# A change to a kernel

A Trainium2 kernel in raw Bass. Each change is traced through the code before it is run; then its result is given, and at the end why.

## The inputs

From the reference program:

~~~python
kernel_name = 'mk_conv_preact_d2_conv_nhwc64_81653b'
_drawn_inputs = setup_inputs
def setup_inputs(seed: int = 0):
    np.random.seed(seed)
    _w = jnp.asarray
    def _rec_inputs():
        import jax
        import jax.numpy as jnp
        _gk = jax.random.key(seed)
        x = -0.000125 + 0.9999 * jax.random.normal(jax.random.fold_in(_gk, 1), (8, 256, 256, 64), jnp.float32)
        return x
    x = _rec_inputs()
    def _L0_conv_setup():
        import jax, jax.numpy as jnp
        import numpy as np
        B, H, W, C = (8, 256, 256, 64)
        M1, M2 = (32, 32)
        SCALE = 1.0 / (C * C)
        def _compl_mul2d(inp, weights):
            return jnp.einsum('bxyi,ioxy->bxyo', inp, weights)
        key = jax.random.key(seed)
        ku, k1, k2, k3, k4 = jax.random.split(key, 5)
        u = jax.random.normal(ku, (B, H, W, C), dtype=jnp.float32)
        wshape = (C, C, M1, M2)
        w_pos_r = SCALE * jax.random.normal(k1, wshape, dtype=jnp.float32)
        w_pos_i = SCALE * jax.random.normal(k2, wshape, dtype=jnp.float32)
        w_neg_r = SCALE * jax.random.normal(k3, wshape, dtype=jnp.float32)
        w_neg_i = SCALE * jax.random.normal(k4, wshape, dtype=jnp.float32)
        return {'u': u, 'w_pos_r': w_pos_r, 'w_pos_i': w_pos_i, 'w_neg_r': w_neg_r, 'w_neg_i': w_neg_i}
    _L0_conv_all = _L0_conv_setup()
    _L0_conv_in = {k: v for k, v in _L0_conv_all.items() if k in ('w_pos_r', 'w_pos_i', 'w_neg_r', 'w_neg_i', )}
    del _L0_conv_all
    def _L1_conv_setup():
        import jax, jax.numpy as jnp
        import numpy as np
        from jax import lax
        N, H, W, C_IN = (16, 112, 112, 64)
        C_OUT, KSIZE, STRIDE, PAD = (64, 3, 1, 1)
        key = jax.random.key(seed)
        kx, kw = jax.random.split(key)
        x = jax.random.normal(kx, (N, H, W, C_IN), dtype=jnp.float32)
        fan_in = KSIZE * KSIZE * C_IN
        fan_out = KSIZE * KSIZE * C_OUT
        std = np.sqrt(2.0 / (fan_in + fan_out)).astype(np.float32)
        kernels = jax.random.normal(kw, (C_OUT, KSIZE, KSIZE, C_IN), dtype=jnp.float32) * std
        return {'x': x, 'kernels': kernels, 'mode': 0}
    _L1_conv_all = _L1_conv_setup()
    _L1_conv_in = {k: v for k, v in _L1_conv_all.items() if k in ('kernels', )}
    del _L1_conv_all
    return {
        "x": x,
        "L0_conv_w_pos_r": _L0_conv_in["w_pos_r"],
        "L0_conv_w_pos_i": _L0_conv_in["w_pos_i"],
        "L0_conv_w_neg_r": _L0_conv_in["w_neg_r"],
        "L0_conv_w_neg_i": _L0_conv_in["w_neg_i"],
        "L1_conv_kernels": _L1_conv_in["kernels"],
    }
def setup_inputs(seed=0):
    import zlib
    import numpy as np
    out = dict(_drawn_inputs(seed))
    spreads = {}
    factors = {'L0_conv_w_pos_r': 64.0,
     'L0_conv_w_pos_i': 64.0,
     'L0_conv_w_neg_r': 64.0,
     'L0_conv_w_neg_i': 64.0}
    for name, (base, spread) in spreads.items():
        noise = np.random.default_rng([zlib.crc32(name.encode()), seed]).standard_normal(out[name].shape)
        drawn = base * np.exp(spread * noise) if base else spread * noise
        out[name] = jnp.asarray(drawn.astype(out[name].dtype))
    for name, factor in factors.items():
        out[name] = (out[name] * factor).astype(out[name].dtype)
    return out
~~~

## The kernel

This version passes the check below. Parts that the changes do not touch are left out, as marked.

~~~python
import numpy as np
import concourse.bass as bass
from concourse import mybir
from contextlib import ExitStack
F32 = mybir.dt.float32
F32R = mybir.dt.float32r
F16 = mybir.dt.float16
ALU = mybir.AluOpType
ACT = mybir.ActivationFunctionType
AX = mybir.AxisListType
P = 128
B, H, W, C = 8, 256, 256, 64
NKX, NKY = 64, 32
NPIX = H * W
GRP = 2
NORM = float(GRP * NPIX)
EPS = 1e-5
RC = 16
CPI = H // RC
NCH = B * CPI
GIVEN = 1
KC = 4
MC = KC * NKY
WSCALE = 8192.0
CW = {}
_at = 0
for _name, _n in (("fw", 2 * 64), ("fh", 4 * 128), ("eh", 512), ("fi", 256), ("ident", 128),
                  ("pair_re", 128), ("pair_all", 128), ("diag2", 64), ("diag_top", 64), ("sgn", 1), ("part_weights", 11)):
    CW[_name] = (_at, _at + _n)
    _at += _n
NCONST = _at
def constants():
    cst = np.zeros((P, NCONST), np.float64)
    def put(name, a):
        cst[:, CW[name][0]:CW[name][1]] = np.asarray(a).reshape(P, -1)
# ... lines 36 to 52 left out
    put("fi", np.concatenate([f, f], 0))
    put("ident", np.eye(P))
    k, m = np.arange(P)[:, None], np.arange(P)[None, :]
    same = (k % C) // GRP == (m % C) // GRP
# ... lines 57 to 65 left out
    def __init__(self, eng, sem, before, steps):
        self.eng, self.sem, self.before, self.steps, self.n = eng, sem, before, steps, 0
    def __call__(self, ins):
        self.start(ins)
        self.settle()
    def start(self, ins):
        self.n += 1
        ins.then_inc(self.sem, 1)
    def settle(self):
        self.eng.wait_ge(self.sem, self.before + self.n)
    def end(self):
        assert self.n == self.steps, self.n
def program(nc, x, w_pos_r, w_pos_i, w_neg_r, w_neg_i, ker, cst_in, out):
    modes_x = nc.dram_tensor("modes_x", [B, P, NKX * NKY], F32, kind="Internal").ap()
    modes_o = nc.dram_tensor("modes_o", [2, B, NKX, NKY * C], F32, kind="Internal").ap()
    with ExitStack() as ctx:
        sb = lambda name, shape, dt=F32: ctx.enter_context(nc.sbuf_tensor(name, shape, dt))
        sem = lambda name: ctx.enter_context(nc.semaphore(name))
        ps = ctx.enter_context(nc.psum_tensor("ps", [P, 8, 512], F32))
        cst = sb("cst", [P, NCONST])
        con = lambda name: cst[:, CW[name][0]:CW[name][1]]
        ident = con("ident")
        ones = sb("ones", [P, P])
        halves = sb("halves", [P, P])
# ... lines 90 to 97 left out
        with ExitStack() as ctx_am:
            room = ctx_am.enter_context(nc.sbuf_tensor("room", [P, 2 * C * MC], F32))
            w_first = [ctx_am.enter_context(nc.semaphore(f"w_in{u}")) for u in range(2)]
            phase_a(nc, x, (w_pos_r, w_pos_i), modes_x, ps, con, cst_in[0:1, 0:8], ident, ones, mean0, dev0, room, w_first)
            phase_m(nc, (w_pos_r, w_pos_i), (w_neg_r, w_neg_i), modes_x, modes_o, ps, con, cst_in[0:1, 0:8], dev0, room, w_first)
        phase_b(nc, x, out, modes_x, modes_o, ps, con, cst_in[0:1, 0:8], ident, ones, halves, taps, w_sq, mean0, dev0, fi_hi, fi_lo)
def setup(nc, cst_in, ker, ps, cst, con, ones, halves, taps, w_sq, fi_hi, fi_lo):
    with ExitStack() as ctx:
        kw = ctx.enter_context(nc.sbuf_tensor("kw", [C, 9, 2, C], F32))
        w_part = ctx.enter_context(nc.sbuf_tensor("w_part", [P, 1], F32))
        w_junk = ctx.enter_context(nc.sbuf_tensor("w_junk", [P, 3 * 4 * C], F32))
        raw = ctx.enter_context(nc.sbuf_tensor("raw_taps", [P, 3, 4 * C], F32))
        sem = lambda name: ctx.enter_context(nc.semaphore(name))
        consts_in, kernels_in, filled, turned, squared, summed, split = map(
            sem, ("consts_in", "kernels_in", "filled", "turned", "w_squared", "w_summed", "fi_split"))
        block = ctx.enter_context(nc.Block())
        @block.sync
        def _(sync):
            sync.dma_start(cst[:, :], cst_in).then_inc(consts_in, 16)
            for r in range(2):
                sync.dma_start(kw[:, :, r, :], ker.rearrange("o y x i -> o (y x) i")).then_inc(kernels_in, 16)
        @block.tensor
        def _(pe):
            pe.wait_ge(consts_in, 16)
            pe.wait_ge(kernels_in, 32)
            ident64 = con("ident")[0:C, 0:C]
            for tap in range(9):
                last = nc.tensor.transpose(ps[:, tap // 8, (tap % 8) * C:(tap % 8 + 1) * C],
                                           kw[:, tap, :, :].rearrange("o r i -> o (r i)"), ident64)
            last.then_inc(turned, 1)
            pe.wait_ge(squared, 1)
            pe.wait_ge(filled, 2)
            nc.tensor.matmul(ps[:, 2, 0:1], halves[:, :], w_part[:, :], start=True, stop=True).then_inc(summed, 1)
        @block.vector
        def _(dve):
            nc.vector.memset(ones[:, :], 1.0).then_inc(filled, 1)
            nc.vector.memset(halves[:, :], 0.5).then_inc(filled, 1)
            nc.vector.memset(raw[:, :, :], 0.0).then_inc(filled, 1)
            dve.wait_ge(filled, 3)
            dve.wait_ge(turned, 1)
            for dx in range(3):
                for r in range(2):
                    for q in range(r, r + 3):
                        tap = (r + 2 - q) * 3 + dx
                        last = nc.vector.tensor_copy(raw[C * r:C * r + C, dx, C * q:C * q + C],
                                                     ps[C * r:C * r + C, tap // 8, (tap % 8) * C:(tap % 8 + 1) * C])
            last.then_inc(filled, 1)
            dve.wait_ge(filled, 4)
            flat = raw[:, :, :].rearrange("p a e -> p (a e)")
            nc.vector.scalar_tensor_tensor(w_junk[:, :], flat, 1.0, flat, ALU.mult, ALU.mult,
                                           accum_out=w_part[:, :]).then_inc(squared, 1)
            part = lambda i: taps[:, i, :, :].rearrange("p q o -> p (q o)")
            nc.vector.tensor_copy(part(0), raw[:, 0, :])
            nc.vector.tensor_copy(part(1), raw[:, 2, :]).then_inc(squared, 1)
            dve.wait_ge(squared, 2)
            nc.vector.tensor_tensor(raw[:, 0, :], raw[:, 0, :], raw[:, 2, :], ALU.add).then_inc(filled, 1)
            dve.wait_ge(filled, 5)
            nc.vector.tensor_scalar(raw[:, 0, :], raw[:, 0, :], 0.5, None, ALU.mult).then_inc(filled, 1)
            dve.wait_ge(filled, 6)
            nc.vector.scalar_tensor_tensor(part(2), raw[:, 1, :], 0.5, raw[:, 0, :], ALU.mult, ALU.add)
            nc.vector.scalar_tensor_tensor(part(3), raw[:, 1, :], 0.5, raw[:, 0, :], ALU.mult, ALU.subtract)
            dve.wait_ge(consts_in, 16)
            nc.vector.tensor_copy(fi_hi[:, :], con("fi")).then_inc(split, 1)
            dve.wait_ge(split, 1)
            nc.vector.tensor_tensor(fi_lo[:, :], con("fi"), fi_hi[:, :].bitcast(F32), ALU.subtract)
            dve.wait_ge(summed, 1)
            nc.vector.tensor_copy(w_sq[:, :], ps[:, 2, 0:1])
def weight_pairs(w_pair):
    return [w.rearrange("i o (m k) y -> m i o (k y)", k=2 * KC) for w in w_pair]
def phase_a(nc, x, w_pos, modes_x, ps, con, con_in, ident, ones, mean0, dev0, room, w_first):
    NX = 8
    CB = 4
    CG = 16
    KB = 8
    NTR, NHG, NKB = C // CB, C // CG, NKY // KB
    FIRST = 2
    POOL_ADDS = (4, 6, 9, 11, 14)
    DVE_SUMS = tuple(n for n in range(CPI) if n != FIRST and n not in POOL_ADDS)
    NDS, NPA = len(DVE_SUMS), len(POOL_ADDS)
    HDFT_AT = (1, 3, 6, 9)
    TURN_AT = (10, 11, 12, 13)
    SUMS_AT = 15
    RED_AT = 1
    x_v = x.rearrange("b (n r) (p j) c -> (b n) p r (j c)", r=RC, j=2)
    with ExitStack() as ctx:
        sb = lambda name, shape, dt=F32: ctx.enter_context(nc.sbuf_tensor(name, shape, dt))
        sem = lambda name: ctx.enter_context(nc.semaphore(name))
        xt = room[:, :].rearrange("p (u r e) -> p u r e", u=NX, r=RC)
        sq = sb("a_sq", [P, 3, RC * 2 * C])
        acc = sb("a_acc", [P, RC * 2 * C])
        gw = sb("a_gw", [P, C, P])
        gh = sb("a_gh", [P, C, P])
        xh = sb("a_xh", [P, NKY, C])
        xc = sb("a_xc", [P, NKX, NKY])
        red = sb("a_red", [P, NDS + 1, C // GRP])
        tot = sb("a_tot", [P, C // GRP])
        red4 = sb("a_red4", [P, 2, C // GRP, GRP])
        tmp = sb("a_tmp", [P, 20])
        seed = sb("a_seed", [1, 8])
        x_in = [sem(f"x_in{u}") for u in range(NX)]
        dft_done, dft_evac = sem("dft_done"), sem("dft_evac")
        sq_done, sq_summed, sq_pool_added = sem("sq_done"), sem("sq_summed"), sem("sq_pool_added")
        acc_summed, totalled = sem("acc_summed"), sem("totalled")
        turned, gh_even, gh_odd = sem("gw_turned"), sem("gh_even"), sem("gh_odd")
        hdft_done, xh_evac = sem("hdft_done"), sem("xh_evac")
        mode_turned, xc_evac = sem("mode_turned"), sem("xc_evac")
        red_ready, sums_done, stats_step = sem("red_ready"), sem("sums_done"), sem("stats_step")
        xc_ready, xc_stored = sem("xc_ready"), sem("xc_stored")
        block = ctx.enter_context(nc.Block())
        STATS = 6
        fw = con("fw").rearrange("p (j k) -> p j k", j=2)
        fh = con("fh").rearrange("p (g f k) -> p g f k", g=2, f=2)
        @block.sync
        def _(sync):
            def load(n, u):
                for half in (slice(0, RC // 2), slice(RC // 2, RC)):
                    sync.dma_start(xt[:, u, half, :], x_v[n][:, half]).then_inc(x_in[u], 16)
            for u in range(NX):
                load(u, u)
            with sync.Fori(0, NCH // NX - 1) as t:
                for u in range(NX):
                    sync.wait_ge(dft_done, t * NX + (u + 1))
                    sync.wait_ge(sq_done, t * NX + (u + 1))
                    load(t * NX + (u + NX), u)
            sync.wait_ge(dft_done, NCH)
            sync.wait_ge(sq_done, NCH)
            first = room[:, :].rearrange("p (o m) -> p o m", o=C)
            sync.dma_start(first[0:C, :, :], weight_pairs(w_pos)[0][0]).then_inc(w_first[0], 16)
        @block.tensor
        def _(pe):
            def over_h(b, q):
                pe.wait_ge(gh_even, b * (NTR // 2) + NTR // 2)
                pe.wait_ge(gh_odd, b * (NTR // 2) + NTR // 2)
                pe.wait_ge(xh_evac, b * NHG + (q + 1))
                pe.wait_ge(xc_ready, b + GIVEN)
                for n, (g, f) in enumerate(((0, 0), (0, 1), (1, 0), (1, 1))):
                    lo = 64 * g + 32 * f
                    last = nc.tensor.matmul(ps[:, 6 + q % 2, :], fh[:, g, f, :],
                                            gh[:, CG * q:CG * (q + 1), lo:lo + NKY], start=(n == 0), stop=(n == 3))
                last.then_inc(hdft_done, 1)
            def turn_modes(b, q):
                pe.wait_ge(xh_evac, b * NHG + (NHG + 2))
                pe.wait_ge(xc_evac, b * NKB + (q + 1))
                for i in range(KB // 2):
                    ky = KB * q + 2 * i
                    last = nc.tensor.transpose(ps[:, 2 + q % 2, i * P:(i + 1) * P],
                                               xh[:, ky:ky + 2, :].rearrange("p y c -> p (y c)"), ident)
                last.then_inc(mode_turned, 1)
            def sums(b):
                pe.wait_ge(xc_evac, b * NKB + (NKB + 2))
                pe.wait_ge(red_ready, b + 1 + GIVEN)
                nc.tensor.matmul(ps[:, 6, 0:1], red4[:, :, :, :].rearrange("p a g e -> p (a g e)"),
                                 ones[:, 0:1], start=True, stop=True)
                nc.tensor.matmul(ps[:, 6, 1:2], con("pair_re"), xc[:, 0, 0:1],
                                 start=True, stop=True).then_inc(sums_done, 1)
            def rest(b, n):
                if n in HDFT_AT:
                    over_h(b, HDFT_AT.index(n))
                if n in TURN_AT:
                    turn_modes(b, TURN_AT.index(n))
                if n == SUMS_AT:
                    sums(b)
            def image(b, first=False):
                for n in range(CPI):
                    pe.wait_ge(x_in[n % NX], (b * (CPI // NX) + n // NX) * 32 + 32)
                    pe.wait_ge(dft_evac, b * CPI + (n + 1))
                    for j in range(2):
                        for g in range(2):
                            last = nc.tensor.matmul(ps[64 * g:64 * g + 64, n % 2, :], fw[:, j, :],
                                                    xt[:, n % NX, 8 * g:8 * g + 8, C * j:C * j + C],
                                                    start=(j == 0), stop=(j == 1))
                    last.then_inc(dft_done, 1)
                    if not first:
                        rest(b - 1, n)
                pe.wait_ge(dft_evac, b * CPI + (CPI + 2))
                for q in range(NTR):
                    if q >= 4:
                        pe.wait_ge((gh_even, gh_odd)[q % 2], b * (NTR // 2) + ((q - 4) // 2 + 1))
                    for i in range(CB):
                        last = nc.tensor.transpose(ps[:, 2 + q % 4, i * P:(i + 1) * P], gw[:, CB * q + i, :], ident)
                    last.then_inc(turned, 1)
            image(0, first=True)
            with pe.Fori(1, B) as b:
                image(b)
            for n in range(CPI):
                rest(B - 1, n)
        @block.scalar
        def _(act):
            def take_modes(b, q):
                if q == 0:
                    act.wait_ge(xc_stored, b * 16 + 16)
                act.wait_ge(mode_turned, b * NKB + (q + 1) + GIVEN)
                bank = ps[:, 2 + q % 2, :].rearrange("p (y f k) -> p f k y", y=KB // 2, f=2)
                for f in range(2):
                    for e in range(2):
                        last = nc.scalar.activation(xc[C * f:C * f + C, :, KB * q + e:KB * (q + 1):2],
                                                    bank[C * e:C * e + C, f, :, :], ACT.Copy)
                last.then_inc(xc_evac, 1)
            def image(b, first=False):
                for n in range(CPI):
                    act.wait_ge(x_in[n % NX], (b * (CPI // NX) + n // NX) * 32 + 32)
                    if n == FIRST:
                        act.wait_ge(acc_summed, b + GIVEN)
                        to = acc[:, :]
                    elif n in POOL_ADDS:
                        act.wait_ge(sq_pool_added, b * NPA + POOL_ADDS.index(n) + GIVEN)
                        to = sq[:, 2, :]
                    else:
                        k = DVE_SUMS.index(n)
                        if not first or k >= 2:
                            act.wait_ge(sq_summed, b * NDS + (k - 1) + GIVEN)
                        to = sq[:, k % 2, :]
                    nc.scalar.activation(to, xt[:, n % NX, :, :].rearrange("p r e -> p (r e)"),
                                         ACT.Square).then_inc(sq_done, 1)
                    if not first and n - 1 in TURN_AT:
                        take_modes(b - 1, TURN_AT.index(n - 1))
                act.wait_ge(hdft_done, b * NHG + GIVEN)
                for q in range(0, NTR, 2):
                    act.wait_ge(turned, b * NTR + (q + 1) + GIVEN)
                    nc.scalar.activation(gh[:, CB * q:CB * (q + 1), :].rearrange("p c k -> p (c k)"),
                                         ps[:, 2 + q % 4, :], ACT.Copy).then_inc(gh_even, 1)
            image(0, first=True)
            with act.Fori(1, B) as b:
                image(b)
            act.wait_ge(dft_done, NCH)
            act.wait_ge(sq_done, NCH)
            first = room[:, :].rearrange("p (o m) -> p o m", o=C)
            act.dma_start(first[C:P, :, :], weight_pairs(w_pos)[1][0]).then_inc(w_first[0], 16)
            for q in range(NKB):
                take_modes(B - 1, q)
        @block.vector
        def _(dve):
            def sum_chunk(b, n):
                if n in DVE_SUMS:
                    k = DVE_SUMS.index(n)
                    dve.wait_ge(sq_done, b * CPI + (n + 1))
                    if k == 0:
                        dve.wait_ge(totalled, b + GIVEN)
                    nc.vector.tensor_reduce(red[:, k, :], sq[:, k % 2, :].rearrange("p (m g e) -> p g m e", g=C // GRP, e=GRP),
                                            AX.XY, ALU.add).then_inc(sq_summed, 1)
            def sum_acc(b):
                dve.wait_ge(sq_pool_added, b * NPA + NPA + GIVEN)
                nc.vector.tensor_reduce(red[:, NDS, :], acc[:, :].rearrange("p (m g e) -> p g m e", g=C // GRP, e=GRP),
                                        AX.XY, ALU.add).then_inc(acc_summed, 1)
            def group(b):
                dve.wait_ge(acc_summed, b + 1 + GIVEN)
                dve.wait_ge(sq_summed, b * NDS + NDS + GIVEN)
                dve.wait_ge(sums_done, b + GIVEN)
                nc.vector.tensor_reduce(tot[:, :], red[:, :, :].rearrange("p n g -> p g n"), AX.X, ALU.add).then_inc(totalled, 1)
                dve.wait_ge(totalled, b + 1 + GIVEN)
                for a in range(2):
                    last = nc.vector.tensor_copy(red4[:, a, :, :], tot[:, :].unsqueeze(2).broadcast_to([P, C // GRP, GRP]))
                last.then_inc(red_ready, 1)
            def take_h(b, q):
                if q == 0:
                    dve.wait_ge(mode_turned, b * NKB + GIVEN)
                dve.wait_ge(hdft_done, b * NHG + (q + 1) + GIVEN)
                nc.vector.tensor_copy(xh[:, :, CG * q:CG * (q + 1)],
                                      ps[:, 6 + q % 2, :].rearrange("p (c y) -> p y c", c=CG)).then_inc(xh_evac, 1)
            def stats(b):
                dve.wait_ge(sums_done, b + 1 + GIVEN)
                step = Chain(dve, stats_step, b * STATS, STATS)
                step(nc.vector.tensor_copy(tmp[:, 0:2], ps[:, 6, 0:2]))
                step(nc.vector.tensor_scalar(mean0[:, bass.ds(b, 1)], tmp[:, 1:2], 1.0 / NORM, None, ALU.mult))
                step(nc.vector.tensor_tensor(tmp[:, 2:3], tmp[:, 1:2], mean0[:, bass.ds(b, 1)], ALU.mult))
                step(nc.vector.tensor_tensor(dev0[:, bass.ds(b, 1)], tmp[:, 0:1], tmp[:, 2:3], ALU.subtract))
                step(nc.vector.tensor_scalar(tmp[:, 3:4], mean0[:, bass.ds(b, 1)], float(-NPIX), None, ALU.mult))
                step(nc.vector.tensor_tensor(xc[0:C, 0, 0:1], xc[0:C, 0, 0:1], tmp[0:C, 3:4], ALU.add))
                step.end()
                nc.vector.memset(tmp[:, 2:3], 0.0).then_inc(xc_ready, 1)
            def rest(b, n):
                if n == RED_AT:
                    sum_acc(b)
                    group(b)
                if n - 1 in HDFT_AT:
                    take_h(b, HDFT_AT.index(n - 1))
            def image(b, first=False):
                dve.wait_ge(turned, b * NTR + GIVEN)
                for n in range(CPI):
                    dve.wait_ge(dft_done, b * CPI + (n + 1))
                    nc.vector.tensor_copy(gw[:, :, 8 * n:8 * n + 8],
                                          ps[:, n % 2, :].rearrange("p (r c) -> p c r", c=C)).then_inc(dft_evac, 1)
                    if not first:
                        rest(b - 1, n)
                    if 1 <= n:
                        sum_chunk(b, n - 1)
                dve.wait_ge(hdft_done, b * NHG + GIVEN)
                for q in range(1, NTR, 2):
                    dve.wait_ge(turned, b * NTR + (q + 1) + GIVEN)
                    nc.vector.tensor_copy(gh[:, CB * q:CB * (q + 1), :].rearrange("p c k -> p (c k)"),
                                          ps[:, 2 + q % 4, :]).then_inc(gh_odd, 1)
                sum_chunk(b, CPI - 1)
                if not first:
                    stats(b - 1)
            for i, (s, given) in enumerate(((dft_evac, 2), (xh_evac, 2), (xc_evac, 2), (sq_summed, GIVEN),
                                            (sq_pool_added, GIVEN), (acc_summed, GIVEN), (totalled, GIVEN),
                                            (hdft_done, GIVEN), (turned, GIVEN), (sums_done, GIVEN), (mode_turned, GIVEN),
                                            (red_ready, GIVEN), (xc_ready, GIVEN))):
                nc.vector.memset(tmp[:, 4 + i:5 + i], 0.0).then_inc(s, given)
            image(0, first=True)
            with dve.Fori(1, B) as b:
                image(b)
            for n in range(CPI):
                rest(B - 1, n)
            stats(B - 1)
        @block.gpsimd
        def _(pool):
            def adds(b):
                for k, n in enumerate(POOL_ADDS):
                    pool.wait_ge(sq_done, b * CPI + (n + 1))
                    pool.wait_ge(sq_pool_added, b * NPA + k + GIVEN)
                    nc.gpsimd.tensor_tensor(acc[:, :], acc[:, :], sq[:, 2, :], ALU.add).then_inc(sq_pool_added, 1)
            def store(b):
                pool.wait_ge(xc_ready, b + 1 + GIVEN)
                pool.dma_start(modes_x[b], xc[:, :, :].rearrange("p k y -> p (k y)")).then_inc(xc_stored, 16)
            pool.dma_start(seed[:, :], con_in).then_inc(xc_stored, 16)
            adds(0)
            with pool.Fori(1, B) as b:
                adds(b)
                store(b - 1)
            store(B - 1)
            pool.wait_ge(xc_stored, B * 16 + 16)
def phase_m(nc, w_pos, w_neg, modes_x, modes_o, ps, con, con_in, dev0, room, w_first):
    NM = NKX // KC
    NW = 4
    TQ = 4
    KT = NKY // TQ
    with ExitStack() as ctx:
        sb = lambda name, shape, dt=F32: ctx.enter_context(nc.sbuf_tensor(name, shape, dt))
        sem = lambda name: ctx.enter_context(nc.semaphore(name))
        wt_rest = sb("m_w", [P, C, 2 * MC])
        wt = [room[:, :].rearrange("p (o m) -> p o m", o=C), wt_rest[:, :, :]]
        xs = sb("m_x", [P, 2, B, MC])
        st = sb("m_s", [P, 2, MC, 4 * B])
        ot = sb("m_o", [P, 2, KC, KT * C])
        seed = sb("m_seed", [1, 2, 8])
        rstd = sb("m_rstd", [P, 6, B])
        w_in = w_first
        xs_in = [sem(f"xs_in{u}") for u in range(2)]
        s_ready, o_done, o_evac, norm_step = sem("s_ready"), sem("o_done"), sem("o_evac"), sem("norm_step")
        var_ready, sqrt_done = sem("m_var_ready"), sem("m_sqrt_done")
        o_stored = [sem(f"o_stored{u}") for u in range(2)]
        block = ctx.enter_context(nc.Block())
        xs_v = modes_x.rearrange("b p (m e) -> m p b e", e=MC)
        w_v = [weight_pairs(pair) for pair in (w_pos, w_neg)]
        o_v = modes_o.rearrange("q b (m k) (t e) -> m t (q b) k e", k=KC, t=TQ)
        NJ = NM // 2
        HALF = NJ // 2
        def part_of(j, ri):
            return wt[j % 2][C * ri:C * ri + C, :, :], w_v[j // HALF][ri][j % HALF]
        @block.sync
        def _(sync):
            for j in range(1, NJ):
                if j >= 2:
                    sync.wait_ge(o_done, (2 * j - 3) * KC + (2 * KC + GIVEN))
                sync.dma_start(*part_of(j, 0)).then_inc(w_in[j % 2], 16)
        @block.tensor
        def _(pe):
            with pe.Fori(0, NM // NW) as t:
                for w in range(NW):
                    u = w % 2
                    if w % 2 == 0:
                        pe.wait_ge(w_in[w // 2], t * 32 + 32)
                    pe.wait_ge(s_ready, t * NW + (w + 1))
                    for k in range(KC):
                        pe.wait_ge(o_evac, t * (NW * KC) + (KC * w + k + 1))
                        for i in range(KT):
                            for tq in range(TQ):
                                mode = k * NKY + tq * KT + i
                                last = nc.tensor.matmul(ps[32 * tq:32 * tq + 32, KC * u + k, C * i:C * i + C],
                                                        st[:, u, mode, :], wt[w // 2][:, :, MC * u + mode], start=True, stop=True)
                        last.then_inc(o_done, 1)
        @block.vector
        def _(dve):
            nc.vector.memset(rstd[:, 5, 0:1], 0.0).then_inc(o_done, KC + GIVEN)
            nc.vector.memset(rstd[:, 5, 1:2], 0.0).then_inc(o_evac, 8)
            step = Chain(dve, norm_step, 0, 9)
            step(nc.vector.memset(st[:, :, :, 2 * B:], 0.0))
            step(nc.vector.tensor_scalar(rstd[:, 3, :], dev0[:, :], 1.0 / NORM, 0.0, ALU.mult, ALU.max))
            step(nc.vector.tensor_scalar(rstd[:, 3, :], rstd[:, 3, :], EPS, None, ALU.add))
            nc.vector.memset(rstd[:, 5, 0:1], 0.0).then_inc(var_ready, 1)
            dve.wait_ge(sqrt_done, 1)
            step(nc.vector.reciprocal(rstd[:, 0, :], rstd[:, 4, :]))
            step(nc.vector.tensor_tensor(rstd[:, 0, :], rstd[:, 0, :], rstd[:, 3, :], ALU.mult))
            step(nc.vector.tensor_tensor(rstd[:, 0, :], rstd[:, 0, :], rstd[:, 4, :], ALU.add))
            step(nc.vector.tensor_scalar(rstd[:, 5, :], rstd[:, 0, :], 0.5, None, ALU.mult))
            step(nc.vector.reciprocal(rstd[:, 0, :], rstd[:, 5, :]))
            step(nc.vector.tensor_scalar(rstd[:, 1, :], rstd[:, 0, :], con("sgn"), None, ALU.mult))
            step.end()
            with dve.Fori(0, NM // 2) as t:
                for u in range(2):
                    dve.wait_ge(xs_in[u], t * 16 + 16)
                    dve.wait_ge(o_done, t * (2 * KC) + KC * u + GIVEN)
                    cols = lambda q: st[:, u, :, q * B:(q + 1) * B].rearrange("p m b -> p b m")
                    scale = lambda row: rstd[:, row, :].unsqueeze(2).broadcast_to([P, B, MC])
                    nc.vector.tensor_tensor(cols(0), xs[:, u, :, :], scale(1), ALU.mult)
                    nc.vector.tensor_tensor(cols(1)[C:P], xs[0:C, u, :, :], scale(0)[0:C], ALU.mult)
                    nc.vector.tensor_tensor(cols(1)[0:C], xs[C:P, u, :, :], scale(0)[C:P], ALU.mult).then_inc(s_ready, 1)
        @block.scalar
        def _(act):
            act.dma_start(*part_of(1, 1)).then_inc(w_in[1], 16)
            act.wait_ge(var_ready, 1)
            nc.scalar.activation(rstd[:, 4, :], rstd[:, 3, :], ACT.Sqrt).then_inc(sqrt_done, 1)
            for n in range(NM):
                u = n % 2
                act.wait_ge(o_stored[u], n // 2 * 64 + 16)
                for k in range(KC):
                    act.wait_ge(o_done, KC * n + (k + 1 + KC) + GIVEN)
                    nc.scalar.activation(ot[:, u, k, :], ps[:, KC * u + k, :], ACT.Copy).then_inc(o_evac, 1)
                if u == 1 and n // 2 + 2 < NJ:
                    act.dma_start(*part_of(n // 2 + 2, 1)).then_inc(w_in[n // 2 % 2], 16)
        @block.gpsimd
        def _(pool):
            def load_x(n):
                pool.dma_start(xs[:, n % 2, :, :], xs_v[n]).then_inc(xs_in[n % 2], 16)
            def store(n):
                u = n % 2
                pool.wait_ge(o_evac, KC * n + (KC + 8))
                for tq in range(TQ):
                    pool.dma_start(o_v[n, tq], ot[32 * tq:32 * tq + 2 * B, u, :, :]).then_inc(o_stored[u], 16)
            for u in range(2):
                load_x(u)
            for u in range(2):
                pool.dma_start(seed[:, u, :], con_in).then_inc(o_stored[u], 16)
            for n in range(NM):
                if n + 2 < NM:
                    pool.wait_ge(s_ready, n + 1)
                    load_x(n + 2)
                store(n)
            for u in range(2):
                pool.wait_ge(o_stored[u], NM // 2 * 64 + 16)
def phase_b(nc, x, out, modes_x, modes_o, ps, con, con_in, ident, ones, halves, taps, w_sq, mean0, dev0, fi_hi, fi_lo):
    RB = 8
    NB = H // RB
    NBLK = B * NB
    OB = 2
    NY = H // 4
    NG = B * NY
    NXC = H // RC
    XU = 3
    RING = 16
    ZW = W + 2
    PH = P
    PARTS = (2, 3, 0, 1)
    NP = len(PARTS)
    NV = NP - 1
    NOT = NKY // 8
    NHB = 8
    NTB = 2 * NHB
    CT = C // (2 * NHB)
    HH = H // 2
    NF = 3
# ... lines 550 to 552 left out
    with ExitStack() as ctx:
        sb = lambda name, shape, dt=F32: ctx.enter_context(nc.sbuf_tensor(name, shape, dt))
        sem = lambda name: ctx.enter_context(nc.semaphore(name))
# ... lines 556 to 593 left out
        YG = 8
        YE = 2
        SLOT = 4
        CG = NP + 1
        STEPS = 30
        banks_at = lambda k: [g for g in (2 * k + NF, 2 * k + NF + 1) if g < NG]
        TB0 = 6
        t_slot = lambda bn, hf, q: q % TB0 if bn == 0 and hf == 0 else q % 2
        LOAD_XM, LOAD_OM, TURN = (0, 5), (2, 3), (8, 9, 10, 11)
        GROUP, NORMS, ROOT_SD, ROOT_FRO, HIGH_W = 15, 18, 18, 20, 29
        PIECES_AT = (9, 10, 11, 12, 13, 14, 16, 17, 19, 28, 29, 30, 31)
        T_LATER = 20
        def t_bank_at(k):
            b, kb = divmod(k, NB)
            if kb < NHB:
                return b, 1, kb
            if T_LATER <= kb < T_LATER + NHB and b + 1 < B:
                return b + 1, 0, kb - T_LATER
            return None
        def next_image_at(k, whens):
            b, kb = divmod(k, NB)
            return whens.index(kb) if b + 1 < B and kb in whens else None
        @block.sync
        def _(sync):
            def load_x(m):
                for j in range(2):
                    sync.dma_start(xt[:, m % XU, j, :, :], x_v[m // NXC, m % NXC][:, j]).then_inc(x_in[m % XU], 16)
            for u in range(OB):
                sync.dma_start(seed[:, u, :], con_in).then_inc(out_stored[u], 16)
            sync.wait_ge(om_in, 32)
            for m in range(XU):
                load_x(m)
            for k in range(NBLK):
                if k % 2 == 0 and k // 2 + XU < B * NXC:
                    sync.wait_ge(y_done, 2 * k + 4 + YG)
                    load_x(k // 2 + XU)
                sync.wait_ge(out_evac, NV * (k + 1) + NV)
                sync.dma_start(out_v[k // NB, k % NB], ob[:, k % OB, :, :]).then_inc(out_stored[k % OB], 16)
            for u in range(OB):
                sync.wait_ge(out_stored[u], NBLK // OB * 16 + 16)
        @block.tensor
        def _(pe):
            def turn_modes(bn, q):
                if q == 0:
                    pe.wait_ge(om_in, bn * 32 + 32)
                    pe.wait_ge(t_lo, bn * NTB + GIVEN)
                if q >= 2:
                    pe.wait_ge(squares_done, bn * NOT + (q - 1))
                for i in range(4):
                    ky = 8 * q + 2 * i
                    last = nc.tensor.transpose(ps[:, S0 + q % 2, i * P:(i + 1) * P],
                                               om[bn % 2][:, ky:ky + 2, :].rearrange("p y c -> p (y c)"), ident)
                last.then_inc(oc_turned, 1)
            def group_sums(bn):
                pe.wait_ge(part_ready, bn + 1 + GIVEN)
                pe.wait_ge(squares_done, bn * NOT + NOT)
                nc.tensor.matmul(ps[:, S0, 0:1], con("pair_all"), col["part"], start=True, stop=True)
                nc.tensor.matmul(ps[:, S0, 1:2], con("pair_re"), col["dc"], start=True, stop=True).then_inc(group_done, 1)
            def norm_sums(bn):
                pe.wait_ge(var_ready, bn + 1)
                nc.tensor.matmul(ps[:, S0, 2:3], halves[:, :], col["var"], start=True, stop=True).then_inc(sig_done, 1)
                pe.wait_ge(mean_ready, bn + 1)
                nc.tensor.matmul(ps[:, S0 + 1, 0:C], ones[:, :], diag[:, :], start=True, stop=True).then_inc(mrow_done, 1)
            def t_bank(bn, hf, q):
                if hf == 0 and q == 0:
                    pe.wait_ge(om_fixed, bn + 1)
                    pe.wait_ge(fro_ready, bn + 1)
                first = bn == 0 and hf == 0
                if first and q >= TB0:
                    pe.wait_ge(t_lo, q - TB0 + 1 + GIVEN)
                if not first and (hf == 1 or q >= 2):
                    pe.wait_ge(t_lo, bn * NTB + (hf * NHB + q - 1) + GIVEN)
                for i in range(CT):
                    for half in range(2):
                        c = CT * q + i + half * (C // 2)
                        for f in range(2):
                            lo = 64 * half + 32 * f
                            last = nc.tensor.matmul(ps[lo:lo + NKY, S0 + t_slot(bn, hf, q), i * HH:(i + 1) * HH],
                                                    om[bn % 2][:, :, c], eh[:, f, hf * HH:(hf + 1) * HH],
                                                    start=True, stop=True)
                last.then_inc(t_done, 1)
            def y_pixels(g):
# ... lines 676 to 681 left out
                for k in range(2):
                    r = (g % 4) * 4 + 2 * k
                    for jj in range(2):
                        j = 1 - jj
                        nc.tensor.matmul(ps[:, bank, k * W + jj * P:k * W + (jj + 1) * P],
                                         xt[:, m % XU, j, r:r + 2, :].rearrange("p r c -> p (r c)"), ident, is_transpose=True,
                                         start=(k == 0 and jj == 0), stop=False, skip_group_check=True)
            def y_waves(g):
                b, n = divmod(g, NY)
# ... lines 691 to 693 left out
                for k in range(2):
                    r = 4 * n + 2 * k
                    for f in (fi_hi, fi_lo):
                        last = nc.tensor.matmul(ps[:, bank, k * W:(k + 1) * W],
                                                th[:, r:r + 2, :].rearrange("p r c -> p (r c)"), f[:, :],
                                                start=False, stop=(f is fi_lo and k == 1), skip_group_check=True)
                last.then_inc(y_done, 1)
            def product(k, i):
# ... lines 702 to 710 left out
                pairs = range(4 * kb - (0 if first_block else 1), 4 * kb + (4 if last_block else 5))
                pairs = sorted(pairs, key=lambda q: not 4 * kb <= q < 4 * kb + 4)
                part = PARTS[i]
                n, total = 0, 3 * len(pairs)
                for z, w in ((zh, wh[b % 2]), (zl, wh[b % 2]), (zh, wl[b % 2])):
                    for pair in pairs:
                        row = 2 * pair - 1 - RB * kb
                        q0, q1 = max(0, -row), min(4, RB - row)
                        last = nc.tensor.matmul(
                            ps[:, CV + i, (row + q0) * C:(row + q1) * C],
                            z[:, pair % RING, part, :],
# ... lines 722 to 734 left out
            for k in range(NBLK):
# ... lines 736 to 740 left out
                late = k % NB == T_LATER
                if t_bank_at(k) and not late:
                    t_bank(*t_bank_at(k))
                for i in range(NP):
                    product(k, i)
                    if i == 1:
                        turn = next_image_at(k, TURN)
                        if turn is not None:
                            turn_modes(b + 1, turn)
                        if next_image_at(k, (GROUP,)) is not None:
                            group_sums(b + 1)
                        if next_image_at(k, (NORMS,)) is not None:
                            norm_sums(b + 1)
                        if t_bank_at(k) and late:
                            t_bank(*t_bank_at(k))
        def z_slot(t, g):
            return t[:, (2 * g) % RING:(2 * g) % RING + 2, :, :].rearrange("p k v e -> p (k v e)")
        def v_slot(g):
            return vb[:, g % 4, :, :, :].rearrange("p k v e -> p (k v e)")
        @block.scalar
        def _(act):
            def load_om(bn, ri):
                if bn >= 2:
                    act.wait_ge(t_done, (bn - 1) * NTB + GIVEN)
                act.dma_start(om[bn % 2][NKX * ri:NKX * ri + NKX, :, :].rearrange("p y o -> p (y o)"),
                              modes_o[ri, bn]).then_inc(om_in, 16)
            def load_xm(bn, piece):
                act.wait_ge(part_ready, bn + GIVEN)
                rows = slice(NKX // 2 * piece, NKX // 2 * (piece + 1))
                act.dma_start(xm[:, rows, :].rearrange("p k y -> p (k y)"),
                              modes_x[bn].rearrange("p (k y) -> p k y", y=NKY)[:, rows, :].rearrange("p k y -> p (k y)")).then_inc(xm_in, 16)
            def take_modes(bn, q):
                if q == 0:
                    act.wait_ge(part_ready, bn + GIVEN)
                act.wait_ge(oc_turned, bn * NOT + (q + 1))
                bank = ps[:, S0 + q % 2, :].rearrange("p (y f k) -> p f k y", y=4, f=2)
                for f in range(2):
                    last = nc.scalar.activation(oc[C * f:C * f + C, :, 8 * q:8 * q + 8:2], bank[0:C, f, :, :], ACT.Copy)
                if bn > 0:
                    for f in range(2):
                        last = nc.scalar.activation(oc[C * f:C * f + C, :, 8 * q + 1:8 * q + 8:2], bank[C:P, f, :, :], ACT.Copy)
                last.then_inc(oc_evac, 1)
                act.wait_ge(oc_evac, bn * NOT + (q + 1))
                if bn == 0:
                    act.wait_ge(oc_first, q + 1)
                acc = terms[:, bn % 2, q:q + 1]
                if q == 0:
                    rest = ps[0:C, S0, P:]
                    nc.scalar.activation(rest, rest, ACT.Square, accum_out=acc[0:C])
                    low, acc = ps[C:P, S0, :], acc[C:P]
                else:
                    low = ps[:, S0 + q % 2, :]
                nc.scalar.activation(low, low, ACT.Square, accum_out=acc).then_inc(squares_done, 1)
            def root_sd(bn):
                act.wait_ge(var_ready, bn + 1)
                nc.scalar.activation(col["sd"], col["var"], ACT.Sqrt).then_inc(sd_ready, 1)
            def root_fro(bn):
                act.wait_ge(fro_ready, bn + 1)
                nc.scalar.activation(col["froot"], col["fro"], ACT.Sqrt).then_inc(froot_ready, 1)
            def high_weights(bn):
                act.wait_ge(f_ready, bn + 1)
                nc.scalar.activation(wh[bn % 2][:, :, :, :], taps[:, :, :, :], ACT.Copy, scale=col["f"]).then_inc(next_wh_ready, 1)
                if bn > 0:
                    act.wait_ge(next_ready, bn)
                for r in range(2):
                    half = slice(C * r, C * r + C)
                    last = nc.scalar.activation(wc[half, :, :], taps[half, 2:4, 1 + r, :], ACT.Copy, scale=col["f"][half])
                last.then_inc(wc_made, 1)
            def t_high(bn, hf, q):
                if q == 0 and bn > 0:
                    act.wait_ge(y_done, (bn - 1) * NY + (hf + 1) * (NY // 2) + YG)
                act.wait_ge(t_done, bn * NTB + (hf * NHB + q + 1) + GIVEN)
                for half in range(2):
                    c = CT * q + half * (C // 2)
                    last = nc.scalar.activation(
                        th[64 * half:64 * half + 64, hf * HH:(hf + 1) * HH, c:c + CT],
                        ps[64 * half:64 * half + 64, S0 + t_slot(bn, hf, q), :].rearrange("p (c h) -> p h c", c=CT),
                        ACT.Copy)
                last.then_inc(t_hi, 1)
            def take_y(g):
                act.wait_ge(y_done, g + 1 + YG)
                act.wait_ge(v_diff, g - 1 + SLOT)
                nc.scalar.activation(yb[:, g % 2, :, 1:1 + W], ps[:, Y0 + g % 2, :].rearrange("p (k w) -> p k w", k=2),
                                     ACT.Copy).then_inc(y_evac, 1)
            def high(g, k):
                for s in (v_sum, v_diff):
                    act.wait_ge(s, g + 1 + SLOT)
                if k > 0:
                    act.wait_ge(conv_done, (k - 1) * NP + CG)
                if g % NY == 0:
                    act.wait_ge(f_ready, g // NY + 1)
                nc.scalar.activation(z_slot(zh, g), v_slot(g), ACT.Copy, scale=of("rstd", g // NY)).then_inc(z_hi, 1)
            def take_m1(k):
                act.wait_ge(conv_done, NP * k + 1 + CG)
                act.wait_ge(out_evac, NV * k + 1)
                nc.scalar.activation(m1[:, :], ps[:, CV, :], ACT.Copy, scale=of("inv_f", k // NB)).then_inc(m1_evac, 1)
            for ri in range(2):
                load_om(0, ri)
# ... lines 839 to 853 left out
            for k in range(NBLK):
# ... lines 855 to 862 left out
                piece = next_image_at(k, LOAD_XM)
                if piece is not None:
                    load_xm(b + 1, piece)
                ri = next_image_at(k, LOAD_OM)
                if ri is not None:
                    load_om(b + 1, ri)
                turn = next_image_at(k, TURN)
                if turn is not None:
                    take_modes(b + 1, turn)
                if next_image_at(k, (ROOT_SD,)) is not None:
                    root_sd(b + 1)
                if next_image_at(k, (ROOT_FRO,)) is not None:
                    root_fro(b + 1)
                if next_image_at(k, (HIGH_W,)) is not None:
                    high_weights(b + 1)
        @block.vector
        def _(dve):
            v = nc.vector
            def take_first_modes(q):
                dve.wait_ge(oc_turned, q + 1)
                bank = ps[:, S0 + q % 2, :].rearrange("p (y f k) -> p f k y", y=4, f=2)
                for f in range(2):
                    last = v.tensor_copy(oc[C * f:C * f + C, :, 8 * q + 1:8 * q + 8:2], bank[C:P, f, :, :])
                last.then_inc(oc_first, 1)
                dve.wait_ge(oc_first, q + 1)
            def cross(q):
                def piece(bn, step):
                    acc = terms[:, bn % 2, 4 + q:5 + q]
                    ky = slice(8 * q + (q == 0), 8 * q + 8)
                    dve.wait_ge(oc_evac, bn * NOT + (q + 1))
                    if q == 0:
                        dve.wait_ge(xm_in, bn * 32 + 32)
                    step.start(v.scalar_tensor_tensor(xm[:, :, ky], xm[:, :, ky], 1.0, oc[:, :, ky], ALU.mult, ALU.mult, accum_out=acc))
# ... lines 896 to 905 left out
            def whole_part(bn, step):
                acc = terms[:, bn % 2, :]
                step.settle()
                step(v.scalar_tensor_tensor(xm[:, :, 0], xm[:, :, 0], 1.0, oc[:, :, 0], ALU.mult, ALU.mult, accum_out=acc[:, 8:9]))
                dve.wait_ge(squares_done, bn * NOT + NOT)
                step(v.scalar_tensor_tensor(xm[:, 0, 0:11], acc[:, :], 1.0, con("part_weights"), ALU.mult, ALU.mult,
                                            accum_out=col["part"]))
                v.memset(sc[:, 47:48], 0.0).then_inc(part_ready, 1)
            def moments(bn, step):
                dve.wait_ge(group_done, bn + 1)
                step.start(v.tensor_scalar(col["mean_d"], ps[:, S0, 1:2], 1.0 / NORM, None, ALU.mult))
                step.start(v.scalar_tensor_tensor(col["w1"], ps[:, S0, 0:1], 1.0 / NPIX, dev0[:, bn:bn + 1], ALU.mult, ALU.add))
                step.settle()
                step.start(v.tensor_tensor(col["mean"], col["mean_d"], mean0[:, bn:bn + 1], ALU.add))
                step.start(v.scalar_tensor_tensor(col["w2"], ps[:, S0, 1:2], 1.0 / NORM, col["mean_d"], ALU.mult, ALU.mult))
            def variance(bn, step):
                step.settle()
                step.start(v.scalar_tensor_tensor(col["w1"], col["w1"], 1.0 / NORM, col["w2"], ALU.mult, ALU.subtract))
                v.tensor_scalar(diag[:, :], con("diag_top"), col["mean"], None, ALU.mult).then_inc(mean_ready, 1)
                step.settle()
                v.tensor_scalar(col["var"], col["w1"], 0.0, EPS, ALU.max, ALU.add).then_inc(var_ready, 1)
# ... lines 927 to 956 left out
            def weights(bn, step):
                flat = lambda t: t[:, :, :, :].rearrange("p a q o -> p (a q o)")
                dve.wait_ge(next_wh_ready, bn + 1)
                step.start(v.scalar_tensor_tensor(flat(wl[bn % 2]), flat(taps), col["f"], flat(wh[bn % 2]), ALU.mult, ALU.subtract))
                dve.wait_ge(wc_made, bn + 1)
                wide = con("diag2").unsqueeze(1).broadcast_to([P, 2, C])
                step.start(v.scalar_tensor_tensor(wc[:, :, :], wide, col["sigma_f"], wc[:, :, :], ALU.mult, ALU.add))
# ... lines 964 to 975 left out
            def t_low(bn, hf, q):
# ... lines 977 to 984 left out
                last.then_inc(t_lo, 1)
            def sums(g):
                dve.wait_ge(y_evac, g + 1 + YE)
                dve.wait_ge(z_lo, g + 1)
                even = yb[:, g % 2, :, 1 + PH:1 + W]
                odd = ps[:, Y0 + g % 2, :].rearrange("p (k w) -> p k w", k=2)[:, :, 0:PH]
                v.tensor_tensor(vb[:, g % 4, :, 2, :], even, odd, ALU.add)
                v.tensor_tensor(vb[:, g % 4, :, 3, :], even, odd, ALU.subtract).then_inc(v_sum, 1)
            def low(g):
                dve.wait_ge(z_hi, g + 1)
                v.scalar_tensor_tensor(z_slot(zl, g), v_slot(g), of("rstd", g // NY), z_slot(zh, g),
                                       ALU.mult, ALU.subtract).then_inc(z_lo, 1)
# ... lines 997 to 1028 left out
            weights(0, step)
            sums(0)
            centre(0, step)
            for g in range(NF):
                if g + 1 < NF:
                    sums(g + 1)
                low(g)
            for k in range(NBLK):
# ... lines 1037 to 1042 left out
                for g in new[:1]:
                    sums(g)
                if k > 0:
                    take(k - 1, 3)
                for g in new[1:]:
                    sums(g)
                piece = next_image_at(k, PIECES_AT)
                if piece is not None:
                    pieces[piece](b + 1, step)
                for g in new:
# ... lines 1053 to 1059 left out
        def _(pool):
            def diffs(g):
                pool.wait_ge(y_evac, g + 1 + YE)
                pool.wait_ge(z_lo, g + 1)
                cols = yb[:, g % 2, :, :].rearrange("p k (g e) -> p k g e", g=2)
                nc.gpsimd.tensor_tensor(vb[:, g % 4, :, 0:2, :], cols[:, :, :, 0:PH], cols[:, :, :, 1:1 + PH], ALU.subtract)\
                    .then_inc(v_diff, 1)
            def add_mean(k):
                pool.wait_ge(m1_evac, k + 1 + GIVEN)
                if k % NB == 0:
                    pool.wait_ge(next_ready, k // NB + 1)
                rows = m1[:, :].rearrange("p (r o) -> p r o", o=C)
                nc.gpsimd.tensor_tensor(rows, rows, mrow[k // NB % 2][:, :].unsqueeze(1).broadcast_to([P, RB, C]), ALU.add)\
                    .then_inc(m1_ready, 1)
            for g in range(NF):
                diffs(g)
            for k in range(NBLK):
                for g in banks_at(k):
                    diffs(g)
                add_mean(k)
_INS = ["x", "L0_conv_w_pos_r", "L0_conv_w_pos_i", "L0_conv_w_neg_r", "L0_conv_w_neg_i", "L1_conv_kernels"]
def kernel(**inputs):
# ... lines 1082 to 1088 left out
    for name, a in arrays.items():
        args.append(nc.dram_tensor(name, a.shape, mybir.dt.from_np(a.dtype), kind="ExternalInput").ap())
    out = nc.dram_tensor("out", (B, H, W, C), F32, kind="ExternalOutput").ap()
# ... lines 1092 to 1095 left out
~~~

## The check

Each version is built for the chip and then run in the instruction-level simulator with its race detector on. The run must end, and the outputs must be finite and agree with the reference within bounds. A version can fail by a data race, a semaphore race, a deadlock, NaN or inf, wrong values, a read of memory that it has not written, or a refusal by the build. The simulator fills memory that was never written with NaN and refuses most reads of bytes that still belong to an earlier tile. The race detector takes semaphore waits and drains, with what follows from them, as order. Queue order serves between TensorE's matmuls and transposes, except in the row-tile case below; on another engine it does not order a compute instruction's write after an earlier compute instruction's read, whatever the distance. It also counts as data races, when nothing orders them, two engines on one PSUM bank and 32-partition quadrant, reads included; two matmuls from different row tiles of one tiling mode into one bank and quadrant; and two Pool instructions in which different Q7 cores both read or both write the same 16 partitions, the cores being counted from each operand's start partition. A wait on an engine's compute instruction covers its earlier compute instructions. Most reads of SBUF or PSUM bytes last written under another tensor's name are refused, padding included.

## Change 1, to the kernel above

~~~diff
--- before.py
+++ after.py
@@ -174,9 +174,9 @@
     POOL_ADDS = (4, 6, 9, 11, 14)
     DVE_SUMS = tuple(n for n in range(CPI) if n != FIRST and n not in POOL_ADDS)
     NDS, NPA = len(DVE_SUMS), len(POOL_ADDS)
-    HDFT_AT = (1, 3, 6, 9)
+    HDFT_AT = (2, 4, 6, 8)
     TURN_AT = (10, 11, 12, 13)
-    SUMS_AT = 15
+    SUMS_AT = 5
     RED_AT = 1
     x_v = x.rearrange("b (n r) (p j) c -> (b n) p r (j c)", r=RC, j=2)
     with ExitStack() as ctx:
@@ -255,8 +255,6 @@
                     over_h(b, HDFT_AT.index(n))
                 if n in TURN_AT:
                     turn_modes(b, TURN_AT.index(n))
-                if n == SUMS_AT:
-                    sums(b)
             def image(b, first=False):
                 for n in range(CPI):
                     pe.wait_ge(x_in[n % NX], (b * (CPI // NX) + n // NX) * 32 + 32)
@@ -271,16 +269,21 @@
                         rest(b - 1, n)
                 pe.wait_ge(dft_evac, b * CPI + (CPI + 2))
                 for q in range(NTR):
+                    if q == 2 and not first:
+                        pe.wait_ge(xc_evac, (b - 1) * NKB + (NKB + 2))
                     if q >= 4:
                         pe.wait_ge((gh_even, gh_odd)[q % 2], b * (NTR // 2) + ((q - 4) // 2 + 1))
                     for i in range(CB):
-                        last = nc.tensor.transpose(ps[:, 2 + q % 4, i * P:(i + 1) * P], gw[:, CB * q + i, :], ident)
+                        last = nc.tensor.transpose(ps[:, 2 + (q + 2) % 4, i * P:(i + 1) * P], gw[:, CB * q + i, :], ident)
                     last.then_inc(turned, 1)
+                    if not first and q == SUMS_AT:
+                        sums(b - 1)
             image(0, first=True)
             with pe.Fori(1, B) as b:
                 image(b)
             for n in range(CPI):
                 rest(B - 1, n)
+            sums(B - 1)
         @block.scalar
         def _(act):
             def take_modes(b, q):
@@ -315,7 +318,7 @@
                 for q in range(0, NTR, 2):
                     act.wait_ge(turned, b * NTR + (q + 1) + GIVEN)
                     nc.scalar.activation(gh[:, CB * q:CB * (q + 1), :].rearrange("p c k -> p (c k)"),
-                                         ps[:, 2 + q % 4, :], ACT.Copy).then_inc(gh_even, 1)
+                                         ps[:, 2 + (q + 2) % 4, :], ACT.Copy).then_inc(gh_even, 1)
             image(0, first=True)
             with act.Fori(1, B) as b:
                 image(b)
@@ -385,7 +388,7 @@
                 for q in range(1, NTR, 2):
                     dve.wait_ge(turned, b * NTR + (q + 1) + GIVEN)
                     nc.vector.tensor_copy(gh[:, CB * q:CB * (q + 1), :].rearrange("p c k -> p (c k)"),
-                                          ps[:, 2 + q % 4, :]).then_inc(gh_odd, 1)
+                                          ps[:, 2 + (q + 2) % 4, :]).then_inc(gh_odd, 1)
                 sum_chunk(b, CPI - 1)
                 if not first:
                     stats(b - 1)
~~~

### Trace

1. The diff, hunk by hunk.
 - Hunk 1: `HDFT_AT` goes from (1, 3, 6, 9) to (2, 4, 6, 8), and `SUMS_AT` from 15 (a chunk number) to 5 (now a transpose group number). It affects PE `over_h`, DVE `take_h`, PSUM banks 6 and 7, `hdft_done` and `xh_evac`.
 - Hunk 2: `rest` on PE loses `sums(b)`.
 - Hunk 3: PE gains a wait on `xc_evac` before group q = 2. The `gw` transposes go to bank `2 + (q + 2) % 4`. `sums(b - 1)` runs after group 5, and `sums(B - 1)` follows the final `rest` loop.
 - Hunks 4 and 5: the ACT and DVE copies into `gh` read bank `2 + (q + 2) % 4`.

2. Hunk 1, progress of the H transform. PE chunk n waits `dft_evac, b * CPI + (n + 1)`; with 2 given, that means chunk n-2 is evacuated. `over_h(b, 0)` comes after chunk 2, and DVE takes it at n = 3 (`n - 1 in HDFT_AT`). Later pairs are PE 4 / DVE 5, PE 6 / DVE 7, PE 8 / DVE 9.
 - Does a cycle arise? At PE n = 6, q = 2 waits `xh_evac, b * NHG + 3`; two are given, so only take 0 (DVE n = 3) is needed. q = 3 at n = 8 needs take 1 (DVE n = 5).
 - DVE at n = 9 first waits for chunk 9 and then for `hdft_done` of q = 3, issued by PE after chunk 8. PE reaches chunk 9 once chunk 7 is evacuated, which precedes that take. No cycle.

3. `turn_modes` at n = 10 waits `xh_evac, b * NHG + (NHG + 2)`, all four takes. The last is at DVE n = 9, and PE has already issued chunk 9, so it is reachable. `xh` reuse: `take_h` q = 0 waits `mode_turned, b * NKB + GIVEN`, all four turns of the image before, which PE issued an image earlier. That holds.

4. Bank map for `gw` transposes: q = 0 to 3 gives banks 4, 5, 2, 3; q = 4 to 7 the same again; q = 12 to 15 gives 4, 5, 2, 3. Writer and both readers use the same formula, so ACT (even q) reads banks 4 and 2, and DVE (odd q) reads 5 and 3. Reuse at q >= 4 is of the bank of q-4; the wait on `gh_even` or `gh_odd` of `b * 8 + ((q - 4) // 2 + 1)` covers it. For q = 4 that is 8b + 1, the copy of q = 0; for q = 15 it is 8b + 6 on `gh_odd`, the copy of q = 11. Those semaphores have no given count, so the numbers are exact.

5. Who else uses banks 2 to 5 between images? `turn_modes(b - 1, q)` writes banks 2, 3, 2, 3 in image b at n = 10 to 13. The last readers of banks 2 and 3 before that are the `gh` copies of q = 14 (ACT) and q = 15 (DVE) from image b-1. `over_h(b - 1, 0)` at n = 2 waits both `gh_even` and `gh_odd` for `(b - 1) * 8 + 8`, so every copy is complete, and PE passes that before n = 10. The same wait covers banks 4 and 5 (q = 12, 13) for groups 0 and 1 of image b.

6. Was a wait lost with `sums` at n = 15? The old one held `xc_evac, b * NKB + (NKB + 2)` ahead of the `gw` groups. Now groups 0 and 1 go out without it, into banks 4 and 5, which the turns never touch. Groups 2 and 3 would overwrite banks 2 and 3, which ACT reads in `take_modes`. `if q == 2 and not first: pe.wait_ge(xc_evac, (b - 1) * NKB + (NKB + 2))` sits in front. At b = 1 this is 6: two given plus four takes. At b = 7 it is 30: two plus 28. All takes of image b-1 are done, so ACT no longer reads the banks. `image(0, first=True)` has no turns before it.

7. Can that wait be met? ACT runs `take_modes(b - 1, q)` at n = 11 to 14, before its `gh` loop. The first take waits `xc_stored, (b - 1) * 16 + 16`: the seed plus stores 0 to b-2. `store(b - 2)` is issued by Pool after `adds(b - 1)`, and needs `stats(b - 2)`, at the end of DVE image b-1, which needs `sums(b - 2)` after q = 5 of PE image b-1. All precede image b. ACT chunk 14 waits for the Pool add of chunk 11, also reachable, and none of these wait on groups 2 and later of image b.

8. `sums(b - 1)` after group 5. It waits `xc_evac` (already met at q = 2) and `red_ready, b + 1`. `group(b - 1)` runs on DVE at n = 1 of image b and waits `sums_done, (b - 1) + GIVEN`, meaning sums 0 to b-2; the last came in image b-1. So `red_ready` is met long before PE reaches q = 5. Groups 0 to 5 waited at most for `gh` copies 0 and 1, which ACT and DVE make after group 0 and 1. DVE's `stats(b - 1)` follows its whole `gh` loop; PE does not need it for groups 6 to 15. No cycle.

9. Bank 6 at the new place. `over_h` q = 2 wrote bank 6, and the `xh_evac` wait in `turn_modes` covers DVE's read of it. After `sums`, DVE reads `ps[:, 6, 0:2]` in `stats(b - 1)`. The next writer is `over_h(b, 0)` in image b+1, which waits `xc_ready, b + GIVEN`; the `xc_ready` memset follows a settled chain containing that read. So the bank is free. The Trainium skill says of a start flag that it clears bits over the bank, not data, so the second matmul of `sums` leaves column 0 intact, and no accumulation is open in bank 6.

10. Operands of `sums`: `red4` is rewritten by the next `group` only after `sums_done`. `xc[:, 0, 0:1]` is altered by `stats` only after `sums_done`, and by ACT only after `xc_stored`. The later position shortens none of these waits.

11. Final image. PE runs `rest(B - 1, n)` for all n, with turns at 10 to 13, then `sums(B - 1)`. ACT's trailing `take_modes(B - 1, q)` frees banks and meets `xc_evac` 34. `group(B - 1)` waits `sums_done` 8 = one given plus sums 0 to 6; `sums(6)` ran in image 7. DVE's `stats(7)` waits 9, met by the trailing call. `store(7)` follows. Counts close.

12. First image and builder matters: `q == SUMS_AT` is guarded by `not first`, and the index `b - 1` was already used inside the loop by `rest(b - 1, n)`. No new tensor or semaphore appears.

13. Weighing: the riskiest new access is the group 2 transpose into bank 2 while ACT may be reading turned modes there; the added `xc_evac` wait at q = 2 closes it. No fault was met in ordering, counts or values, and the arithmetic is unchanged, so the version is forecast to pass.

Verdict before the run: it passes the check (chance of passing: 95 in 100).

### Result

The version passed the check. It also gave the right result on a Trainium2 chip.

## Why change 1 passed

A near version failed with a data race:

~~~text
PsumBankConflict: PSUM bank conflict (core 0): PE WRITE(ps) and the earlier Activation READ(ps) both use PSUM bank 2, partitions 0-31, and nothing orders them: the earlier instruction is Activation instruction #49 and engine PE is only synchronized with Activation instructions through #46.
Prior Instruction I-1023 : ACT Activation out=[dt.float32@a_xc_set+131088:[[2048, 64], [32, 64], [2, 4]]] in=[dt.float32@ps_set+1088:[[4096, 64], [1, 64], [128, 4]], 0, 1, 0] func=ActivationFunctionType.Copy 
[cut]
~~~

From that version to this one:

~~~diff
--- before.py
+++ after.py
@@ -270,8 +270,10 @@
                 pe.wait_ge(dft_evac, b * CPI + (CPI + 2))
                 for q in range(NTR):
+                    if q == 2 and not first:
+                        pe.wait_ge(xc_evac, (b - 1) * NKB + (NKB + 2))
                     if q >= 4:
                         pe.wait_ge((gh_even, gh_odd)[q % 2], b * (NTR // 2) + ((q - 4) // 2 + 1))
                     for i in range(CB):
-                        last = nc.tensor.transpose(ps[:, 2 + q % 4, i * P:(i + 1) * P], gw[:, CB * q + i, :], ident)
+                        last = nc.tensor.transpose(ps[:, 2 + (q + 2) % 4, i * P:(i + 1) * P], gw[:, CB * q + i, :], ident)
                     last.then_inc(turned, 1)
                     if not first and q == SUMS_AT:
@@ -317,5 +319,5 @@
                     act.wait_ge(turned, b * NTR + (q + 1) + GIVEN)
                     nc.scalar.activation(gh[:, CB * q:CB * (q + 1), :].rearrange("p c k -> p (c k)"),
-                                         ps[:, 2 + q % 4, :], ACT.Copy).then_inc(gh_even, 1)
+                                         ps[:, 2 + (q + 2) % 4, :], ACT.Copy).then_inc(gh_even, 1)
             image(0, first=True)
             with act.Fori(1, B) as b:
@@ -387,5 +389,5 @@
                     dve.wait_ge(turned, b * NTR + (q + 1) + GIVEN)
                     nc.vector.tensor_copy(gh[:, CB * q:CB * (q + 1), :].rearrange("p c k -> p (c k)"),
-                                          ps[:, 2 + q % 4, :]).then_inc(gh_odd, 1)
+                                          ps[:, 2 + (q + 2) % 4, :]).then_inc(gh_odd, 1)
                 sum_chunk(b, CPI - 1)
                 if not first:
~~~

The move most easily breaks in banks 2 and 3. `take_modes(b - 1, q)` on ACT reads bank `2 + q % 2`, and the old `sums` at chunk 15 waited `xc_evac` for all four takes before any `gw` transpose. After the move that wait would follow group 5.

The near version had `2 + q % 4` and no `xc_evac` wait ahead of the groups, so group 0 wrote bank 2 with nothing ordering it behind ACT's third take; the message has PE synchronized with ACT only through #46, and the read is #49. Its message names PE writing and ACT reading bank 2. The ACT operands give the take: input offset 1088 is bank 2 plus 64 (f = 1, e = 0), and the output's column offset 16 is q = 2, the third take. The PE write is likely group 0, since the message prints no PE instruction.

Here `2 + (q + 2) % 4` sends groups 0 and 1 to banks 4 and 5, which the turns do not use. Before group 2, `pe.wait_ge(xc_evac, (b - 1) * NKB + (NKB + 2))` demands every take of the image: 6 at b = 1, 30 at b = 7. Both readers rotate with the writer. The rule comes from the message and from the Trainium skill's PSUM page: two engines may not access one bank and quadrant at once.

The trace in hindsight. Step 6 decided it: it noticed that the old wait left with `sums`, that groups 0 and 1 avoid the turn banks, and that the new wait stands before group 2. Step 7 showed that this wait can be met. Recounted: waits 6, 30 and 34 on `xc_evac`, 8 and 9 on `sums_done`, and the reuse counts 8b + 1 and 8b + 6 all stand. No step rested on left-out lines. The pass settles the doubts about a cycle through `xc_stored`, `red_ready` and `sums_done` in the simulator; the chip run gave the right result too.

To carry over. When a step that carries a wait is moved later on an engine's queue, list the PSUM writes that it used to precede, and check that each one still waits for the other engine's reads of its bank or goes to a bank those reads do not touch.
